# A change to a kernel

A Trainium2 kernel in Tile. Each change is traced through the code before it is run; then its result is given, and at the end why.

## The inputs

From the reference program:

~~~python
kernel_name = 'mk_conv_preact_d4_conv_nhwc128_35ac63'
~~~

The reference program's inputs, by name, type and shape:

~~~text
x: float32 [4, 56, 56, 128]
L0_conv_wq: float32 [128, 128]
L0_conv_bq: float32 [128]
L0_conv_wk: float32 [128, 128]
L0_conv_bk: float32 [128]
L0_conv_wv: float32 [128, 128]
L0_conv_bv: float32 [128]
L0_conv_wo: float32 [128, 128]
L0_conv_bo: float32 [128]
L0_conv_w1: float32 [128, 512]
L0_conv_b1: float32 [512]
L0_conv_w2: float32 [512, 128]
L0_conv_b2: float32 [128]
L0_conv_g1: float32 [128]
L0_conv_be1: float32 [128]
L0_conv_g2: float32 [128]
L0_conv_be2: float32 [128]
L1_conv_We: float32 [128, 256]
L1_conv_be: float32 [128]
L1_conv_Wn: float32 [128, 256]
L1_conv_bn: float32 [128]
L2_conv_wK: float32 [2, 1, 32, 16, 16, 2]
L2_conv_wKs: float32 [32, 1]
L2_conv_bKs: float32 [32]
L2_conv_wQ: float32 [2, 1, 32, 16, 16, 2]
L2_conv_wQs: float32 [32, 1]
L2_conv_bQs: float32 [32]
L2_conv_wV: float32 [2, 1, 32, 16, 16, 2]
L2_conv_wVs: float32 [32, 1]
L2_conv_bVs: float32 [32]
L2_conv_wP: float32 [2, 32, 1, 32, 32, 2]
L2_conv_wPs: float32 [1, 32]
L2_conv_bPs: float32 [1]
L2_conv_wM0: float32 [2, 1, 1, 32, 32, 2]
L2_conv_wM0s: float32 [1, 1]
L2_conv_bM0s: float32 [1]
L2_conv_wM1: float32 [2, 1, 1, 32, 32, 2]
L2_conv_wM1s: float32 [1, 1]
L2_conv_bM1s: float32 [1]
L2_conv_norm_g: float32 [6]
L2_conv_norm_b: float32 [6]
L3_conv_W: float32 [128, 128, 3, 1]
L3_conv_b: float32 [128]
~~~

## The kernel

This version passes the check below. Parts that the changes do not touch are left out, as marked.

~~~python
import math
from contextlib import ExitStack
import numpy as np
import concourse.bacc as bacc
import concourse.bass as bass
import concourse.tile as tile
from concourse import mybir
from concourse.bass_utils import run_bass_kernel_spmd
F32 = mybir.dt.float32
AF = mybir.ActivationFunctionType
ALU = mybir.AluOpType
AX = mybir.AxisListType
PSUM = bass.MemoryType.PSUM
DRAM = bass.MemoryType.DRAM
P = 128
B = 4
HH = 56
TOK = HH * HH
NB = 448
NBLK = TOK // NB
WIN = 49
NPAIR = TOK // (2 * WIN)
KC = 112
NKC = TOK // KC
HEADS = 32
def bc(ap, axis, n):
    ap = ap.unsqueeze(axis)
    shape = list(ap.shape)
    shape[axis] = n
    return ap.to_broadcast(shape)
def blk(j):
    return slice(j * NB, (j + 1) * NB)
class Env:
    pass
def host_constants():
    f = np.float32
    c = {}
    c["ident"] = np.eye(P, dtype=f)
    c["g4"] = np.kron(np.eye(P // 4), np.full((4, 4), 0.25)).astype(f)
    m = np.full((98, 98), -1e30, f)
    m[:49, :49] = 0
    m[49:, 49:] = 0
# ... lines 43 to 55 stand in the diff
    nc.vector.tensor_scalar_mul(k.nident, k.ident, -1.0)
    k.ones = pool.tile([P, P], F32, name="c_ones")
    nc.vector.memset(k.ones, 1.0)
    k.ones_c = pool.tile([P, P], F32, name="c_ones_c")
    nc.vector.memset(k.ones_c, 1.0 / P)
    k.centre = pool.tile([P, P], F32, name="c_centre")
    nc.vector.tensor_scalar_add(k.centre, k.ident, -1.0 / P)
    k.ones_px = pool.tile([P, P], F32, name="c_ones_px")
    nc.vector.memset(k.ones_px, 1.0 / (HH * P))
    k.eps = pool.tile([P, 1], F32, name="c_eps")
    nc.vector.memset(k.eps, 1e-5)
def l0_host(i):
    f = np.float32
    w = {n: i["L0_conv_" + n] for n in ("wq", "wk", "wv", "wo", "w1")}
    for n in ("bq", "bk", "bv", "bo", "b2", "g1", "be1", "g2", "be2"):
        w[n] = i["L0_conv_" + n].reshape(P, 1)
    w["b1"] = i["L0_conv_b1"].reshape(4, P).T
    w["w2"] = i["L0_conv_w2"].reshape(4, P, P).transpose(1, 0, 2)
    for n in "qk":
        wt = np.zeros((P, 2, P), f)
        bt = np.zeros((P, 2), f)
        for p in range(2):
            for j in range(2):
                h = 2 * p + j
                wt[:, p, 64 * j:64 * j + 32] = i["L0_conv_w" + n][:, 32 * h:32 * h + 32]
                bt[64 * j:64 * j + 32, p] = i["L0_conv_b" + n][32 * h:32 * h + 32]
        if n == "k":
            bt[32] = 1.0
            bt[96] = 1.0
        w["w" + n + "2"] = wt
        w["b" + n + "2"] = bt
    return {"w0_" + n: v for n, v in w.items()}
def load_weights(k, pool, I, prefix, w=None, only=None, but=(), queue=None):
    w = w or Env()
    for n, ap in I.items():
        if n.startswith(prefix) and (only is None or n[len(prefix):] in only) and n[len(prefix):] not in but:
            t = pool.tile(list(ap.shape), F32, name="t_" + n)
            (queue or k.nc.sync).dma_start(t, ap)
            setattr(w, n[len(prefix):], t)
    return w
def window_order(x):
    x = np.roll(x, (-3, -3), (1, 2)).reshape(B, 8, 7, 8, 7, P)
    return x.transpose(0, 5, 1, 3, 2, 4).reshape(B, P, TOK)
def group_norm_stats(k, pool, psum, xt, tag):
    nc = k.nc
    st = pool.tile([P, NBLK, 6], F32, tag=tag + "st", name="gn_st")
    for j in range(NBLK):
        nc.vector.bn_stats(st[:, j, :], xt[:, blk(j)])
    mv = pool.tile([P, 2], F32, tag=tag + "mv", name="gn_mv")
    nc.vector.bn_aggr(mv, st.rearrange("p a b -> p (a b)"))
    ps = psum.tile([P, 512], F32, tag="mm", name="gn_ps")
    nc.tensor.matmul(ps[:, 0:1], k.g4, mv[:, 0:1], start=True, stop=True)
    mr = pool.tile([P, 2], F32, tag=tag + "mr", name="gn_mr")
    nc.vector.tensor_copy(mr[:, 0:1], ps[:, 0:1])
    t = pool.tile([P, 1], F32, tag=tag + "t", name="gn_t")
    nc.vector.tensor_sub(t, mv[:, 0:1], mr[:, 0:1])
    nc.vector.tensor_mul(t, t, t)
    nc.vector.tensor_add(t, t, mv[:, 1:2])
    ps2 = psum.tile([P, 512], F32, tag="mm", name="gn_ps2")
    nc.tensor.matmul(ps2[:, 0:1], k.g4, t, start=True, stop=True)
    nc.scalar.activation(t, ps2[:, 0:1], AF.Sqrt, bias=k.eps)
    nc.vector.reciprocal(mr[:, 1:2], t)
    return mr
def apply_norm(k, out, xt, mr):
    k.nc.vector.tensor_scalar(out, xt, mr[:, 0:1], mr[:, 1:2], ALU.subtract, ALU.mult)
def layer_norm(k, pool, psum, src, dst, g, be):
    nc = k.nc
    for j0 in range(0, NBLK, 4):
        js = list(range(j0, min(j0 + 4, NBLK)))
        n = 32 * len(js)
        pv = psum.tile([P, 512], F32, tag="acc", name="ln_pv")
        for q, j in enumerate(js):
            pm = psum.tile([P, 512], F32, tag="mm", name="ln_pm")
            nc.tensor.matmul(pm[:, :NB], k.ones_c, src[:, blk(j)], start=True, stop=True)
            nc.vector.tensor_sub(dst[:, blk(j)], src[:, blk(j)], pm[:, :NB])
            sq = pool.tile([P, NB], F32, tag="sq", name="ln_sq", bufs=2)
            nc.scalar.activation(sq, dst[:, blk(j)], AF.Square)
            nc.tensor.matmul(pv[32 * q:32 * q + 32, :NB], k.ones_c[:, 0:32], sq, start=True, stop=True)
        r = pool.tile([P, NB], F32, tag="rs", name="ln_r", bufs=2)
        nc.scalar.activation(r[:n], pv[:n, :NB], AF.Sqrt, bias=k.eps[:n])
# ... lines 136 to 151 left out
def window_attention(k, w, xw, xf):
    nc, tc = k.nc, k.tc
    scale = 1.0 / math.sqrt(32.0)
    with ExitStack() as es:
        big = es.enter_context(tc.tile_pool(name="w_big", bufs=1))
# ... lines 157 to 178 left out
        for p0 in range(0, NPAIR, 4):
# ... lines 180 to 187 left out
            mask = bc(bc(k.wmask, 1, 4), 1, 4)
# ... lines 189 to 199 left out
            for i in range(4):
                pt = psum.tile([P, 4, P], F32, tag="acc", name="w_pt")
                for h in range(4):
                    nc.tensor.transpose(pt[:T2, h, :T2], sm[:, h, i, :], k.ident[:T2, :T2])
# ... lines 204 to 213 left out
def fast_windows(k, w, xw, xf, mr):
    nc, tc = k.nc, k.tc
    scale = 1.0 / math.sqrt(32.0)
    heads = [slice(32 * h, 32 * h + 32) for h in range(4)]
    halves = [slice(0, 64), slice(64, P)]
    N = 8 * WIN
    NG = TOK // N
    BUFS = 3
    with ExitStack() as es:
        big = es.enter_context(tc.tile_pool(name="w_big", bufs=1))
# ... lines 224 to 228 left out
        for i in range(BUFS):
# ... lines 230 to 241 left out
            fixed.append((xg, kT, qd, vd, pT))
# ... lines 243 to 262 left out
        def score(g):
# ... lines 264 to 271 left out
            nc.scalar.activation(pT[:, :16 * WIN].rearrange("p (a n) -> p a n", a=2), ss[:, :, :8 * WIN], AF.Exp,
                                 scale=scale, bias=k.wkeys)
# ... lines 274 to 288 left out
        def turn(g):
            o = outs.pop(g)
            pt = bank()
            for a in range(2):
                for par in range(2):
                    nc.tensor.transpose(pt[:, (2 * a + par) * P:(2 * a + par + 1) * P],
                                        o[:, a, par].rearrange("p h d -> p (h d)"), k.ident)
# ... lines 296 to 310 left out
def global_attention(k, w, xf):
    nc, tc = k.nc, k.tc
    scale = 1.0 / math.sqrt(32.0)
    with ExitStack() as es:
        big = es.enter_context(tc.tile_pool(name="a_big", bufs=1))
# ... lines 316 to 323 left out
        for j in range(NBLK):
            for p in range(2):
                pm = psum.tile([P, 512], F32, tag="mm", name="a_pk")
                nc.tensor.matmul(pm[:, :NB], w.wk2[:, p, :], h1[:, blk(j)], start=True, stop=True)
                evac(k, 1, ka[:, p, blk(j)], pm[:, :NB], w.bk2[:, p:p + 1])
                pm = psum.tile([P, 512], F32, tag="mm", name="a_pq")
                nc.tensor.matmul(pm[:, :NB], w.wq2[:, p, :], h1[:, blk(j)], start=True, stop=True)
                for i in range(2):
                    o = slice(64 * i, 64 * i + 64)
                    evac(k, i, qa[o, p, i, blk(j)], pm[o, :NB], w.bq2[o, p:p + 1])
# ... lines 334 to 387 left out
def fast_attention(k, w, xf):
    nc, tc = k.nc, k.tc
    scale = 1.0 / math.sqrt(32.0)
    heads = [slice(32 * h, 32 * h + 32) for h in range(4)]
    half = (slice(0, 64), slice(64, 128))
    with ExitStack() as es:
        big = es.enter_context(tc.tile_pool(name="f_big", bufs=1))
# ... lines 395 to 399 left out
        with tc.tile_pool(name="f_ln", bufs=2) as lk, tc.tile_pool(name="f_ps0", bufs=2, space=PSUM) as psum, \
# ... lines 401 to 403 left out
            for j in range(NBLK + 2):
# ... lines 405 to 410 left out
                if j < 2:
                    continue
# ... lines 413 to 456 left out
        def flush(all_=False):
# ... lines 458 to 460 left out
            while late and (all_ or late[0][0] < n):
                _, f, *a = late.pop(0)
                if f is finish:
                    a.append(bank(n % 2))
                    n += 1
                f(*a)
        with tc.manual_schedule(engines={mybir.EngineType.PE}):
            for j in range(NBLK):
# ... lines 469 to 472 left out
                while t < 96:
# ... lines 474 to 482 left out
                    while 4 * (done + 1) <= t:
                        sums(j, done, acc)
                        late.append((n + 2, values, j, done, po, None))
# ... lines 486 to 494 left out
                late.append((n + 2, values, j, 24, po, p24))
                late.append((n + 2, nc.scalar.copy, raw, po[:, :NB]))
                late.append((n + 3, finish, j, raw, acc, p24))
# ... lines 498 to 504 left out
def centre(k, pool, centred, src, squares, j):
    nc = k.nc
    nc.tensor.matmul(centred, k.centre, src, start=True, stop=True)
    squares[j] = pool.tile([P, centred.shape[1]], F32, tag="sq", name="n_sq")
    nc.scalar.activation(squares[j], centred, AF.Square)
def inverse_deviation(k, pool, psum, squares, bufs=2):
    nc = k.nc
    n = squares.shape[1]
# ... lines 513 to 518 left out
def attention_bias(k, w, pool):
    nc = k.nc
    with k.tc.tile_pool(name="b_ps", bufs=1, space=PSUM) as psum:
# ... lines 522 to 525 left out
        for f in range(4):
            nc.tensor.matmul(ps[:, 4 + f:5 + f], w.w1[:, f * P:(f + 1) * P], w.be2, start=True, stop=True)
        for n, t, g in (("fq", w.wq, w.g1), ("fk", w.wk, w.g1), ("fv", w.wv, w.g1), ("f1", w.w1, w.g2)):
            f = pool.tile(list(t.shape), F32, name="w_" + n)
            nc.vector.tensor_scalar_mul(f, t, g)
            setattr(w, n, f)
        for i, (n, bias) in enumerate((("bvo", w.bo), ("fbq", w.bq), ("fbk", w.bk), ("fbv", w.bv))):
            f = pool.tile([P, 1], F32, name="w_" + n)
            nc.vector.tensor_add(f, ps[:, i:i + 1], bias)
            setattr(w, n, f)
# ... lines 536 to 540 left out
def norm_steps(k, x, b, wk, psum):
# ... lines 542 to 549 left out
    nc.tensor.matmul(ps[:, 0:1], k.g4, mv[:, 0:1], start=True, stop=True)
# ... lines 551 to 556 left out
    nc.tensor.matmul(ps[:, 1:2], k.g4, t[:, 0:1], start=True, stop=True)
# ... lines 558 to 565 left out
def input_norms(k, x, pool, wk, psum, between):
# ... lines 567 to 601 left out
    nc.tensor.matmul(pt[0:1, :P], top, k.ident, start=True, stop=True)
    nc.vector.tensor_reduce(k.longest, pt[0:1, :P], AX.X, ALU.max)
def score_bounds(k, w, bounds, wk, psum, limits=(76.0, 64.0)):
    nc = k.nc
    ps = psum.tile([1, 2, 2, 2, P], F32, tag="z_p", name="z_p", bufs=1)
    for layer in range(2):
        for i, (wt, bias) in enumerate(((w.wq, w.bq), (w.wk, w.bk))):
# ... lines 609 to 617 left out
            nc.tensor.matmul(ps[:, layer, i, 1, :], bias, k.ident, start=not layer, stop=True)
    yield
    for layer in range(2):
# ... lines 621 to 623 left out
        bounds.append((both, limits[layer]))
# ... lines 625 to 631 left out
def scores_are_small(k, bounds, pool, wk):
# ... lines 633 to 644 left out
    nc.vector.tensor_scalar(k.small, top, math.sqrt(32.0), None, ALU.is_lt)
    return nc.values_load(k.small[0:1, 0:1], min_val=0, max_val=1)
def mlp(k, w, xf, xw, x1, st):
    nc, tc = k.nc, k.tc
    N = 8 * WIN
    with ExitStack() as es:
        big = es.enter_context(tc.tile_pool(name="m_big", bufs=1))
# ... lines 652 to 654 left out
        parts = [slice(wi * N, (wi + 1) * N) for wi in range(8)]
# ... lines 656 to 664 left out
        for wi in range(9):
            if wi < 8:
                pc = psum.tile([P, 512], F32, tag="mm", name="m_pc", bufs=4)
                centre(k, wk, pc[:, :N], xf[:, parts[wi]], squares, wi)
                nc.scalar.copy(y[:, parts[wi]], pc[:, :N])
            if wi:
                yb = y[:, parts[wi - 1]]
                nc.vector.tensor_mul(yb, yb, inverse_deviation(k, wk, psum, squares.pop(wi - 1), 8))
        ahead = hidden(parts[0])
        for wi, ts in enumerate(parts):
            hT = ahead
            if wi < 7:
                ahead = hidden(parts[wi + 1])
            po = psum.tile([P, 512], F32, tag="acc", name="m_po")
            for f in range(4):
                nc.tensor.matmul(po[:, :N], w.w2[:, f, :], hT[:, f, :], start=(f == 0), stop=(f == 3))
# ... lines 681 to 692 left out
def edge_layer(k, w, x1, st):
# ... lines 694 to 697 left out
    with ExitStack() as es:
        big = es.enter_context(tc.tile_pool(name="e_big", bufs=1))
# ... lines 700 to 726 left out
        def output(j, rest, sums):
            po = psum.tile([P, 512], F32, tag="mm", name="e_po")
            nc.tensor.matmul(po[:, :NB], w.Wn[:, 0, :], xg[:, blk(j)], start=True, stop=False)
            nc.tensor.matmul(po[:, :NB].rearrange("p (l n) -> p l n", l=8), w.nWn, bc(rest, 2, HH),
# ... lines 731 to 736 left out
        with tc.manual_schedule(engines={mybir.EngineType.PE, mybir.EngineType.Activation, mybir.EngineType.DVE}):
# ... lines 738 to 741 left out
            for j in range(NBLK):
                pa, a, c = ready.pop(j)
                acc = psum.tile([P, 4, 512], F32, name="e_acc", bufs=1)
                rest = wk.tile([P, 8], F32, name="e_rest")
                at = {"d": 0, "p": nd}
                for g, e in enumerate(EDGE_TURNS):
# ... lines 748 to 757 left out
                    for q in range(4):
                        for r, o in enumerate(quarters):
                            nc.tensor.matmul(acc[quarters[q], r, :NB], k.ident[o, o],
# ... lines 761 to 768 left out
                    if g == 9:
                        nc.vector.tensor_reduce(rest, c[:, :, 0:nd], AX.X, ALU.add)
                sums = wk.tile([P, 4, NB], F32, name="e_sums")
                nc.scalar.copy(sums, acc[:, :, :NB])
                last = j, rest, sums
                project(j + 2)
            finish(last[0], output(*last))
def edge_weights(k, w, pool):
    for n, t in (("nbe", w.be), ("nbn", w.bn), ("nWn", w.Wn[:, 1, :])):
        r = pool.tile(list(t.shape), F32, name="e_" + n)
        k.nc.vector.tensor_scalar_mul(r, t, -1.0)
        setattr(w, n, r)
def l1_host(i):
    We, Wn = i["L1_conv_We"], i["L1_conv_Wn"]
    W2 = Wn[:, P:].T.reshape(4, 1, 32, P)
    return {
        "w1_W1": We[:, :P].T, "w1_W2": We[:, P:].T, "w1_be": i["L1_conv_be"].reshape(P, 1),
        "w1_Wn": Wn.T.reshape(2, P, P).transpose(1, 0, 2), "w1_bn": i["L1_conv_bn"].reshape(P, 1),
        "w1_Wnq": np.broadcast_to(W2, (4, 4, 32, P)).reshape(4, P, P).transpose(1, 0, 2),
# ... lines 788 to 795 left out
def l2_constants():
    f = np.float32
# ... lines 798 to 801 left out
    def fh(freqs, scale):
        t = 2 * np.pi * np.outer(h, freqs) / 56
        x = [np.concatenate([np.cos(t), -np.sin(t)], 1), np.concatenate([np.sin(t), np.cos(t)], 1)]
        n = len(freqs)
        ix = [np.concatenate([-m[:, n:], m[:, :n]], 1) for m in x]
        return np.stack([np.stack(x, 1), np.stack(ix, 1)], 1) * scale
    def pad(m):
        return np.concatenate([m, np.zeros(m.shape[:-1] + (64 - m.shape[-1],))], -1)
    s = math.sqrt(ND) / NPIX
# ... lines 811 to 814 left out
    sym[:28, :28] = (np.eye(28) + neg) / 2
    sym[28:56, 28:56] = (np.eye(28) - neg) / 2
    def stacked(m):
        o = np.zeros((2, 64) + m.shape[2:])
        o[:, :56] = np.moveaxis(m, 1, 0)
        return o.reshape((P,) + m.shape[2:])
    c["fs"] = np.stack([stacked(pad(fh(RS, v)).transpose(0, 2, 1, 3).reshape(56, 2, P))
                        for v in (s, s * math.sqrt(2))], 1)
    fr = [stacked(pad(fh(RR, v))[:, 0]) for v in (s * math.sqrt(2), s)]
# ... lines 824 to 826 left out
    c["fv"] = np.concatenate([v, np.zeros((8,) + v.shape[1:]), v, np.zeros((8,) + v.shape[1:])])
    t = 2 * np.pi * np.outer(np.arange(56), h) / 56
    c["gh"] = np.stack([np.concatenate([np.cos(t), -np.sin(t)]), np.concatenate([np.sin(t), np.cos(t)])], 1)
    a = 2 * np.pi * np.outer(np.arange(32), w) / 128
    ck = np.where(np.arange(32) == 0, 1.0, 2.0)[:, None]
    c["gw"] = np.concatenate([ck * np.cos(a), -ck * np.sin(a)] * 2)
    c["gv"] = np.concatenate([ck ** 0.5 * np.cos(a), -ck ** 0.5 * np.sin(a)] * 2)
# ... lines 834 to 839 left out
    c["qm"] = m.reshape(P, 4)
# ... lines 841 to 846 left out
    c["qm4"] = m.reshape(P, 5)
    return {n: np.ascontiguousarray(v, f) for n, v in c.items()}
def l2_host(i):
    f = np.float32
    g = {n[len("L2_conv_"):]: v for n, v in i.items() if n.startswith("L2_conv_")}
    w = {}
    def every(v):
        return np.broadcast_to(v, (P,) + v.shape)
# ... lines 855 to 857 left out
    for x, n in enumerate("QK"):
        v = g["w" + n][:, 0]
        v = np.concatenate([v[0][:, :12], v[1]], 1).transpose(1, 3, 2, 0)
# ... lines 861 to 867 left out
        j = list(RS).index(42)
# ... lines 869 to 873 left out
    at = [list(RS).index(r) for r in (12, 13, 40, 41)]
# ... lines 875 to 879 left out
    w["qk4"] = apart.reshape(P, 2, 2, 2, HEADS)
    def rows_of(v):
        v = v.transpose((0, 2, 3, 1) + tuple(range(4, v.ndim)))
        v = v.reshape((2, 60) + v.shape[3:])
        return np.concatenate([v, np.zeros((2, 4) + v.shape[2:], f)], 1).reshape((P,) + v.shape[2:])
    w["qk"] = rows_of(main)
    w["qkr"] = rows_of(back)
    w["qks"] = every(np.stack([g["wQs"][:, 0], g["wKs"][:, 0]]))
    ws = np.stack([g["wQs"][:, 0], g["wKs"][:, 0]]).reshape(2, 2, 2, 8).transpose(2, 0, 1, 3).reshape(2, 1, 2, 16)
    w["qksh"] = np.broadcast_to(ws, (2, 64, 2, 16)).reshape(P, 2, 16)
    def by_head(v):
        v = v[ORDER].reshape(2, 16, 56, 4, 8, 2).transpose(3, 0, 1, 5, 4, 2)
        return v.reshape(P, 2, 8, 56)
    def rows(v):
        return np.concatenate([v[0][:, :24], v[1]], 1)
    v = np.zeros((HEADS, 56, 32, 2), f)
    v[:, :16, :16], v[:, 40:, :16] = g["wV"][0, 0], g["wV"][1, 0]
    w["V"] = by_head(v)
    w["Vrev"] = by_head(v[:, -np.arange(56) % 56])[:32, :, 0]
# ... lines 899 to 904 left out
    w["eye"] = np.eye(HH, dtype=f)
# ... lines 906 to 909 left out
    for n in ("M0", "M1"):
        m = rows(g["w" + n][:, :, 0])[0].transpose(0, 2, 1).copy()
        m[0, :, 0] = 0
        w[n] = np.concatenate([m, m])
        w[n + "rev"] = w[n][np.r_[-np.arange(56) % 56, -np.arange(56) % 56], :, 0]
    w["ms"] = every(np.concatenate([g[n].ravel() for n in ("wM0s", "bM0s", "wM1s", "bM1s")]))
    return {"w2_" + n: v for n, v in w.items()}
def normed_images(k, w, st, b, pools, x2d, xad, ready):
# ... lines 918 to 938 left out
    nc.tensor.matmul(ps[:, 0:1], k.g4, mv[:, 0:1], start=True, stop=True)
# ... lines 940 to 953 left out
    nc.tensor.matmul(ps[:, 1:2], k.g4, t1, start=True, stop=True)
# ... lines 955 to 1045 left out
def value_weights(k, I, w, dd):
    nc, tc = k.nc, k.tc
    with ExitStack() as es:
        wk = es.enter_context(tc.tile_pool(name="d_wk", bufs=1))
        load_weights(k, wk, I, "w2_", w, ("V", "Vrev", "P"))
        half = wk.tile([32, 2, HH], F32, name="d_half")
        nc.vector.tensor_add(half[:, 0, :], w.V[0:32, 0, 0, :], w.Vrev[:, 0, :])
        nc.vector.tensor_sub(half[:, 1, :], w.V[0:32, 1, 0, :], w.Vrev[:, 1, :])
        nc.vector.tensor_scalar_mul(w.V[0:32, :, 0, :], half, 0.5)
        m = wk.tile([P, 8, HH], F32, name="d_m")
        nc.vector.tensor_scalar_add(m, w.V[:, 0], w.pvh[:, 1:2])
# ... lines 1057 to 1059 left out
        nc.vector.tensor_mul(t, w.P[:, 1], w.V[:, 1])
# ... lines 1061 to 1063 left out
        nc.vector.tensor_mul(t2, w.P[:, 0], w.V[:, 1])
        nc.vector.tensor_add(d[:, 1], d[:, 1], t2)
        f = wk.tile([P, 3, 8, HH], F32, name="d_f")
        for ri in range(2):
            flat = d[:, ri].rearrange("p c r -> p (c r)")
            nc.vector.scalar_tensor_tensor(flat, w.V[:, ri].rearrange("p c r -> p (c r)"), w.pvh[:, 0:1], flat,
# ... lines 1070 to 1074 left out
def score_weights(nc, pool, qk, qkr, qks, m, out):
    for x in range(2):
        col0 = qk[:, x, :, 0, :]
        nc.vector.tensor_add(col0[:, 0], col0[:, 0], qkr[:, x, 0])
        nc.vector.tensor_sub(col0[:, 1], col0[:, 1], qkr[:, x, 1])
# ... lines 1080 to 1082 left out
        if qk.shape[3] > 1:
            s = pool.tile([P, HEADS], F32, tag="s", name="q_skip")
            nc.vector.tensor_scalar_mul(s, qks[:, x], m[:, 1:2])
            rest = qk[:, x, 0, 1:, :]
            nc.vector.tensor_add(rest, rest, bc(s, 1, rest.shape[1]))
    t = pool.tile([P] + list(out.shape[2:]), F32, tag="t", name="q_t")
    for n, (i, op) in enumerate(((1, ALU.add), (0, ALU.subtract))):
        nc.vector.tensor_mul(out[:, n], qk[:, 0, 0], qk[:, 1, n])
        nc.vector.tensor_mul(t, qk[:, 0, 1], qk[:, 1, i])
        nc.vector.tensor_tensor(out[:, n], out[:, n], t, op)
def attention_weights(k, I, w, st):
    nc, tc = k.nc, k.tc
    with ExitStack() as es:
        big = es.enter_context(tc.tile_pool(name="q_big", bufs=1))
        wk = es.enter_context(tc.tile_pool(name="q_wk", bufs=2))
        load_weights(k, big, I, "w2_", w, ("qk", "qkr", "qk4"))
        g = big.tile([P, 2, 16, HEADS], F32, name="q_g")
        score_weights(nc, wk, w.qk, w.qkr, w.qks, k.qm, g)
        g4 = big.tile([P, 2, 1, HEADS], F32, name="q_g4")
        score_weights(nc, wk, w.qk4[:, :, 0].rearrange("p x r (c h) -> p x r c h", c=1), w.qk4[:, :, 1], w.qks, k.qm4, g4)
        nc.vector.tensor_scalar_mul(g4[:, 1], g4[:, 1], k.qm4[:, 4:5])
# ... lines 1104 to 1115 left out
        with tc.tile_pool(name="q_ps0", bufs=2, space=PSUM) as psum:
# ... lines 1117 to 1127 left out
        with tc.tile_pool(name="q_ps", bufs=1, space=PSUM) as psum:
            for bp in range(2):
# ... lines 1130 to 1134 left out
                def add(u, x, rows, b2, start=False, stop=False):
                    for hb in range(4):
                        for i in range(2):
                            if b2 is None or b2 == i:
                                o = halves[i] if rows is None else rows
# ... lines 1140 to 1152 left out
                for b2 in range(2):
                    b = 2 * bp + b2
                    for n in range(2):
                        u = wk.tile([P, HEADS, HH], F32, tag="u0", name="q_u4", bufs=3)
                        nc.vector.tensor_mul(u, bc(Tp[:, n, b, :HH], 1, HEADS), bc(g4[:, n, 0, :], 2, HH))
# ... lines 1158 to 1165 left out
                nc.scalar.activation(scf, scf, AF.Exp, scale=1.0 / math.sqrt(ND))
# ... lines 1167 to 1170 left out
        with tc.tile_pool(name="q_ps1", bufs=2, space=PSUM) as psum:
            at = st.AT.rearrange("p (i f) b t -> p b i f t", f=2)
            for b in range(B):
                for i0 in range(0, 8, 4):
                    pt = psum.tile([P, 4, P], F32, name="q_pt")
                    for i in range(4):
                        ii = 2 * (i0 + i)
                        nc.tensor.transpose(pt[:112, i, :], sc[:, b, ii:ii + 2, :].rearrange("p h s -> p (h s)"), k.ident)
                    for i in range(4):
                        copy(k, i, at[:, b, i0 + i], pt[:112, i, :].rearrange("p (f t) -> p f t", f=2)[:, :, :at.shape[4]])
            eye = big.tile([112, 16, HH], F32, name="q_eye")
            fold = big.tile([112, HH], F32, name="q_fold")
            nc.sync.dma_start(fold[:HH], I["w2_eye"])
            nc.sync.dma_start(fold[HH:], I["w2_eye"])
            nc.gpsimd.tensor_mul(eye, bc(fold, 1, 16), bc(pv, 2, HH))
            pa = psum.tile([P, 2, 64], F32, name="q_pa")
            nc.vector.memset(st.AbT, 0.0)
            for b2 in range(2):
                o = slice(64 * b2, 64 * b2 + HH)
                for hp in range(16):
                    nc.tensor.matmul(pa[o], eye[:, hp, :], st.AT[:, hp, b2::2, :], start=(hp == 0), stop=(hp == 15))
# ... lines 1192 to 1257 left out
def attended_rows(k, st, yd):
    nc, tc = k.nc, k.tc
    with tc.tile_pool(name="r_wk", bufs=1) as wk, tc.tile_pool(name="r_ps", bufs=4, space=PSUM) as psum:
        for bp in range(2):
            yr = wk.tile([112, 2, 2, 32, 28], F32, name="r_y")
            for c0 in range(0, 32, 4):
                pt = psum.tile([P, 4, P], F32, name="r_pt")
                for i in range(4):
                    nc.tensor.transpose(pt[:112, i, :], st.y[:, bp, c0 + i].rearrange("p i r -> p (i r)"), k.ident)
# ... lines 1267 to 1270 left out
def mix_images(k, st, wk, psum, xad, xm):
    nc = k.nc
    halves = (slice(0, HH), slice(64, 64 + HH))
    parts = [(bp, w0) for bp in range(2) for w0 in range(0, P, 16)]
    loaded = {}
    def load(u):
        if u < len(parts):
            bp, w0 = parts[u]
            loaded[u] = xs = wk.tile([P, 16, HH], F32, name="x_xs", bufs=2)
            for b2, o in enumerate(halves):
                nc.scalar.dma_start(xs[o], xad[2 * bp + b2, w0:w0 + 16].rearrange("w t h -> t w h"))
# ... lines 1282 to 1296 left out
    for o in halves:
        nc.vector.tensor_add(mix[o], mix[o], bc(k.ident[o, o], 1, 2))
# ... lines 1299 to 1305 left out
    for u, (bp, w0) in enumerate(parts):
# ... lines 1307 to 1315 left out
        for i, o in enumerate(halves):
            nc.scalar.copy(ev[o].rearrange("p b w h -> p b (w h)"), po[o, :, :NB])
            for b2 in range(2):
                w2 = w0 + 8 * i
                nc.scalar.dma_start(xm[2 * bp + b2, w2:w2 + 8].rearrange("w t h -> t w h"), ev[o, b2])
CONV_WEIGHTS = ("M0", "M0rev", "M1", "M1rev", "ms", "nb")
def conv_weights(k, w, pool):
    nc = k.nc
    for m, rev in ((w.M0, w.M0rev), (w.M1, w.M1rev)):
# ... lines 1325 to 1327 left out
        nc.vector.tensor_scalar_mul(m[:, :, 1:], m[:, :, 1:], math.sqrt(2.0))
    inv = 1.0 / math.sqrt(HH + HH - 2)
# ... lines 1330 to 1332 left out
    nc.vector.tensor_add(w.Wr[:, 1, :], w.Wr[:, 1, :], k.ident)
# ... lines 1334 to 1343 left out
def sample_output(k, w, st, b, pools, x2d, xm, yd, out):
    nc = k.nc
    big, wk, psum = pools
    def flat(t):
# ... lines 1348 to 1352 left out
    def by_parity(t):
        return t.rearrange("p (t q) -> p q t", q=2) if len(t.shape) == 2 else t.rearrange("p (t q) h -> p q t h", q=2)
# ... lines 1355 to 1368 left out
    def images(y, mat):
# ... lines 1370 to 1396 left out
    def weighted(z, m, dc=None):
        y = big.tile([112, 2, 32, 28], F32, tag="y", name="o_y", bufs=3)
        s2 = wk.tile([112, 2, 2, 28], F32, tag="s2y", name="o_s2y")
        for i in range(2):
            cs = slice(16 * i, 16 * i + 16)
            ts = []
            for x in range(2):
# ... lines 1404 to 1412 left out
                if dc is not None and i == 0 and x == 0:
                    nc.vector.tensor_scalar_mul(dc, pd[0:1, :, 0:28], w.nms[0:1])
                ts.append(t)
# ... lines 1416 to 1437 left out
    for j, ts, pd in images(y, k.gw):
# ... lines 1439 to 1470 left out
    for j, ts, pd in images(y, k.gv):
# ... lines 1472 to 1486 left out
    for j, ts, pd in images(y, k.gv):
# ... lines 1488 to 1491 left out
        if j == 1:
            yield
    f5 = factor(over_w(s2), w.ng[:, 5:6], "f5")
    yield
    gs = wk.tile([P, NBLK, 6], F32, tag="gs", name="o_gs")
    for j in range(NBLK):
        tj = a0[:, 8 * j:8 * j + 8, :]
        nc.gpsimd.tensor_mul(tj, tj, bc(f5[:, 8 * j:8 * j + 8], 2, HH))
        nc.vector.scalar_tensor_tensor(flat(x)[:, blk(j)], flat(a0)[:, blk(j)], w.bo, flat(x)[:, blk(j)], ALU.add, ALU.add)
        nc.vector.bn_stats(gs[:, j, :], flat(x)[:, blk(j)])
    yield
    mr = group_norm_factors(k, wk, bank, gs)
    nc.vector.tensor_mul(mr[:, 0:1], mr[:, 0:1], mr[:, 1:2])
    nc.vector.tensor_scalar_mul(mr[:, 0:1], mr[:, 0:1], -1.0)
    nc.gpsimd.memset(a[:, 0, :], 0.0)
    nc.gpsimd.memset(a[:, HH + 1, :], 0.0)
    n = a[:, 1:HH + 1, :]
    nc.scalar.activation(n, x, AF.Identity, bias=mr[:, 0:1], scale=mr[:, 1:2])
    nl = wk.tile([P, HH + 2], F32, tag="nl", name="o_nl")
    nc.vector.tensor_reduce(nl, a, AX.X, ALU.add)
    na = wk.tile([P, 3, HH], F32, tag="na", name="o_na")
    nc.vector.tensor_reduce(na[:, 1, :], n.rearrange("p l a -> p a l"), AX.X, ALU.add)
    nc.vector.tensor_sub(na[:, 0, :], na[:, 1, :], n[:, HH - 1, :])
    nc.vector.tensor_sub(na[:, 2, :], na[:, 1, :], n[:, 0, :])
    ps = bank()
    for t in range(3):
        nc.tensor.matmul(ps[:, 0:HH], w.W[:, t, :], nl[:, t:t + HH], start=(t == 0), stop=(t == 2))
    for t in range(3):
        nc.tensor.matmul(ps[:, HH:2 * HH], w.W[:, t, :], na[:, t, :], start=(t == 0), stop=(t == 2))
    s12 = wk.tile([P, 2, HH], F32, tag="s12", name="o_s12")
    nc.vector.tensor_scalar_add(s12[:, 0, :], ps[:, 0:HH], w.bs)
    nc.vector.tensor_copy(s12[:, 1, :], ps[:, HH:2 * HH])
    o = big.tile([P, HH, HH], F32, tag="t", name="o_o")
    nc.gpsimd.tensor_add(o, bc(s12[:, 0, :], 2, HH), bc(s12[:, 1, :], 1, HH))
    yield
    for j0 in range(0, NBLK, 2):
        m = min(2, NBLK - j0)
        pd = banks()
        for i in range(m):
            for t in range(3):
                at = (j0 + i) * NB + t * HH
                nc.tensor.matmul(pd[:, i, :NB], w.Wr[:, t, :], flat(a)[:, at:at + NB], start=(t == 0), stop=(t == 2))
        js = slice(j0 * NB, (j0 + m) * NB)
        oj = flat(o)[:, js]
        o2 = oj.rearrange("p (i x) -> p i x", i=m)
        nc.vector.tensor_add(o2, o2, pd[:, :m, :NB])
        nc.scalar.activation(oj, oj, AF.Relu)
        nc.gpsimd.tensor_add(oj, oj, flat(x)[:, js])
        nc.sync.dma_start(out[b].rearrange("p l a -> p (l a)")[:, js], oj)
        if j0 == 2:
            yield
    yield
def group_norm_factors(k, pool, bank, st):
    nc = k.nc
    mv = pool.tile([P, 2], F32, tag="mv", name="gf_mv")
    nc.vector.bn_aggr(mv, st.rearrange("p a b -> p (a b)"))
    ps = bank()
    nc.tensor.matmul(ps[:, 0:1], k.g4, mv[:, 0:1], start=True, stop=True)
    mr = pool.tile([P, 2], F32, tag="mr", name="gf_mr")
    nc.vector.tensor_copy(mr[:, 0:1], ps[:, 0:1])
    t = pool.tile([P, 1], F32, tag="gt", name="gf_t")
    nc.vector.tensor_sub(t, mv[:, 0:1], mr[:, 0:1])
    nc.vector.tensor_mul(t, t, t)
    nc.vector.tensor_add(t, t, mv[:, 1:2])
    ps = bank()
    nc.tensor.matmul(ps[:, 0:1], k.g4, t, start=True, stop=True)
    nc.scalar.activation(t, ps[:, 0:1], AF.Sqrt, bias=k.eps)
    nc.vector.reciprocal(mr[:, 1:2], t)
    return mr
def outputs(k, w, st, x2d, xm, yd, out):
    tc = k.tc
    with ExitStack() as es:
        pools = [es.enter_context(tc.tile_pool(name=n, bufs=2)) for n in ("o_big", "o_wk")]
        pools.append(es.enter_context(tc.tile_pool(name="o_ps", bufs=2, space=PSUM)))
        samples = [sample_output(k, w, st, b, pools, x2d, xm, yd, out) for b in range(B)]
        turn, live = 0, []
        while samples or live:
            if samples and turn % 10 == 0:
                live.append(samples.pop(0))
            live = [g for g in live if next(g, 0) is None]
# ... lines 1572 to 1578 stand in the diff
        dp = es.enter_context(tc.tile_pool(name="dram", bufs=1, space=DRAM))
        x2d = dp.tile([B, P, HH, HH], F32, name="x2d")
        xad = dp.tile([B, P, HH, HH], F32, name="xad")
        yd = dp.tile([B, 112, 2, 32, 28], F32, name="yd")
        xm = dp.tile([B, P, HH, HH], F32, name="xm")
        x1s = ExitStack()
        x1p = x1s.enter_context(tc.tile_pool(name="x1p", bufs=1, side="right"))
        x1w = x1p.tile([P, HH + 1, HH], F32, name="x1")
        x1 = x1w[:, :HH, :]
        dd = dp.tile([3, 4, 2, 16, NB], F32, name="dd")
        l2p = es.enter_context(tc.tile_pool(name="l2", bufs=1))
        with tc.tile_pool(name="w01", bufs=1) as wp, tc.tile_pool(name="io", bufs=1) as io:
            xw = io.tile([P, TOK], F32, name="xw")
            with ExitStack() as pre:
                xs = pre.enter_context(tc.tile_pool(name="i_x", bufs=B - 1))
# ... lines 1594 to 1605 stand in the diff
                                                              mybir.EngineType.DVE}))
                bounds = []
                def between():
                    yield
                    yield from score_bounds(k, w0, bounds, wk, psum)
                    attention_bias(k, w0, wp)
                    edge_weights(k, w1, wp)
                input_norms(k, x, wp, wk, psum, between())
                small_scores = scores_are_small(k, bounds, wp, wk)
            def first_layers(windows, attention, x, to, loaded=False):
                if not loaded:
                    nc.sync.dma_start(xw, x)
                xf = io.tile([P, TOK], F32, name="xf")
                windows(k, w0, xw, xf)
                attention(k, w0, xf)
                st = io.tile([P, 9, 6], F32, name="x1_st")
                mlp(k, w0, xf, xw, x1, st)
                edge_layer(k, w1, x1, st)
                nc.sync.dma_start(to, x1)
            with tc.If(small_scores > 0) as small:
                for b in range(B):
                    first_layers(lambda *a: fast_windows(*a, k.mr[:, b, :]), fast_attention, I["x"][b], x2d[b],
                                 loaded=b == 0)
            with small.Else():
                with tc.For_i(0, B, 1) as b:
                    first_layers(window_attention, global_attention, I["x"][bass.ds(b, 1)].rearrange("b p t -> (b p) t"),
                                 x2d[bass.ds(b, 1)].rearrange("b p l n -> (b p) l n"))
        l3p = es.enter_context(tc.tile_pool(name="l3", bufs=1))
        load_weights(k, l3p, I, "w3_", w2)
        load_weights(k, l3p, I, "w2_", w2, only=CONV_WEIGHTS)
        st = Env()
        st.x1, st.last = x1w, B - 1
        st.norm = l3p.tile([P, B, 2, HH], F32, name="norm")
        st.AbT = l3p.tile([P, 2, HH], F32, name="AbT")
        st.dc = l3p.tile([1, B, 2, 28], F32, name="dc")
        with tc.tile_pool(name="xh", bufs=1) as xp:
            st.xh = xp.tile([112, B, 2, 32, HH], F32, name="xh")
            st.AT = xp.tile([112, 16, B, 64], F32, name="AT")
            with tc.tile_pool(name="sp", bufs=1) as sp:
                st.S = sp.tile([P, 2, 16, 64], F32, name="S")
                st.iS = sp.tile([P, 2, 16, 64], F32, name="iS")
                st.R = sp.tile([P, 2, 17, 64], F32, name="R")
                st.apart = dp.tile([8, 16, B, 64], F32, name="apart")
                spectra(k, w2, st, x2d, xad)
                x1s.close()
                value_weights(k, I, w2, dd)
                attention_weights(k, I, w2, st)
            ys = ExitStack()
            rp = ys.enter_context(tc.tile_pool(name="y", bufs=1, side="right"))
            st.y = rp.tile([P, 2, 32, 2, HH], F32, name="y")
            attend(k, st, dd, xad, xm)
        attended_rows(k, st, yd)
        ys.close()
        conv_weights(k, w2, l2p)
        outputs(k, w2, st, x2d, xm, yd, out)
def kernel(**inputs):
    i = {n: np.asarray(v) for n, v in inputs.items()}
    arrays = {"in_x": window_order(i["x"])}
# ... lines 1664 to 1677 stand in the diff
~~~

## The check

Each version is built for the chip and then run in the instruction-level simulator with its race detector on. The run must end, and the outputs must be finite and agree with the reference within bounds. A version can fail by a data race, a semaphore race, a deadlock, NaN or inf, wrong values, a read of memory that it has not written, or a refusal by the build. The simulator fills memory that was never written with NaN and refuses most reads of bytes that still belong to an earlier tile. Tile gives a tile its slot at its first write; tiles of one tag take their slots in the order in which the code first writes them, while other ready work may be reordered; a deadlock over slots is found when the kernel is built.

## Change 1, to the kernel above

~~~diff
--- before.py
+++ after.py
@@ -43,13 +43,40 @@
     c["wmask"] = m
     c["wkeys"] = np.where(np.arange(P) % 64 < 49, 0.0, -1e4).astype(f)[:, None]
     return c
-STARTING = ("ident", "g4", "wmask", "wkeys")
-def load_consts(k, pool, C, queue=None):
-    queue = queue or k.nc.sync
-    for name, ap in C.items():
-        t = pool.tile(list(ap.shape), F32, name="c_" + name)
-        queue.dma_start(t, ap)
-        setattr(k, name, t)
+def pack_of(n):
+    if n.startswith("const_"):
+        return "shared" if n[6:] in ("ident", "g4", "wmask", "wkeys") else "images"
+    if n.startswith("in_w0_"):
+        return "edge" if n[6:] in ("wq2", "bq2", "wk2", "bk2") else "first"
+    if n.startswith("in_w1_"):
+        return "edge"
+    if n.startswith("in_w2_") and n[6:] not in ("V", "Vrev", "P", "qk", "qkr", "qk4", "eye") + CONV_WEIGHTS:
+        return "images"
+    return None
+def pack(arrays):
+    rest, parts, places = {}, {}, {}
+    for n, a in arrays.items():
+        p = pack_of(n)
+        if p is None:
+            rest[n] = a
+            continue
+        flat = a.reshape(len(a), -1)
+        c = sum(f.shape[1] for f in parts.setdefault(p, []))
+        parts[p].append(np.pad(flat, ((0, P - len(a)), (0, 0))))
+        places.setdefault(p, []).append((n, a.shape, c))
+    return {**rest, **{"pack_" + p: np.concatenate(f, 1) for p, f in parts.items()}}, places
+def load_pack(k, pool, pack, owners):
+    ap, places = pack
+    t = pool.tile(list(ap.shape), F32, name="t_pack")
+    k.nc.sync.dma_start(t, ap)
+    for n, shape, c in places:
+        v = t[:shape[0], c:c + math.prod(shape[1:])]
+        if len(shape) > 2:
+            dims = ["d%d" % i for i in range(1, len(shape))]
+            v = v.rearrange("p (%s) -> p %s" % (" ".join(dims), " ".join(dims)), **dict(zip(dims, shape[1:])))
+        for prefix, owner in owners:
+            if n.startswith(prefix):
+                setattr(owner, n[len(prefix):], v)
 def make_consts(k, pool):
     nc = k.nc
     k.nident = pool.tile([P, P], F32, name="c_nident")
@@ -1572,7 +1599,7 @@
             turn += 1
 def l3_host(i):
     return {"w3_W": i["L3_conv_W"][:, :, :, 0].transpose(1, 2, 0), "w3_b": i["L3_conv_b"].reshape(P, 1)}
-def build(k, C, I, out):
+def build(k, packs, I, out):
     nc, tc = k.nc, k.tc
     with ExitStack() as es:
         cp = es.enter_context(tc.tile_pool(name="const", bufs=1))
@@ -1594,12 +1621,10 @@
                 x = [xw] + [xs.tile([P, TOK], F32, name="i_x") for _ in range(B - 1)]
                 for b in range(B):
                     nc.sync.dma_start(x[b], I["x"][b])
-                load_consts(k, cp, {n: C[n] for n in STARTING}, nc.scalar)
+                w0, w1, w2 = Env(), Env(), Env()
+                for pool, name in ((cp, "shared"), (wp, "first"), (wp, "edge"), (l2p, "images")):
+                    load_pack(k, pool, packs[name], (("const_", k), ("in_w0_", w0), ("in_w1_", w1), ("in_w2_", w2)))
                 make_consts(k, cp)
-                w0 = load_weights(k, wp, I, "w0_", queue=nc.scalar)
-                w1 = load_weights(k, wp, I, "w1_")
-                load_consts(k, l2p, {n: C[n] for n in C if n not in STARTING})
-                w2 = load_weights(k, l2p, I, "w2_", but=("V", "Vrev", "P", "qk", "qkr", "qk4", "eye") + CONV_WEIGHTS)
                 wk = pre.enter_context(tc.tile_pool(name="i_wk", bufs=2))
                 psum = pre.enter_context(tc.tile_pool(name="i_ps", bufs=2, space=PSUM))
                 pre.enter_context(tc.manual_schedule(engines={mybir.EngineType.PE, mybir.EngineType.Activation,
@@ -1664,14 +1689,15 @@
     for host in (l0_host, l1_host, l2_host, l3_host):
         arrays.update({"in_" + n: v for n, v in host(i).items()})
     arrays.update({"const_" + n: v for n, v in {**host_constants(), **l2_constants()}.items()})
-    arrays = {n: np.ascontiguousarray(v) for n, v in arrays.items()}
+    arrays, places = pack(arrays)
+    arrays = {n: np.ascontiguousarray(v, np.float32) for n, v in arrays.items()}
     nc = bacc.Bacc("TRN2", target_bir_lowering=False, num_devices=1)
     aps = {n: nc.dram_tensor(n, a.shape, mybir.dt.from_np(a.dtype), kind="ExternalInput").ap() for n, a in arrays.items()}
     out = nc.dram_tensor("out", (B, P, HH, HH), F32, kind="ExternalOutput").ap()
     with tile.TileContext(nc) as tc:
         k = Env()
         k.nc, k.tc = nc, tc
-        build(k, {n[6:]: a for n, a in aps.items() if n.startswith("const_")},
+        build(k, {p: (aps["pack_" + p], places[p]) for p in places},
               {n[3:]: a for n, a in aps.items() if n.startswith("in_")}, out)
     r = run_bass_kernel_spmd(nc, [arrays], core_ids=[0])
     return r.results[0]["out"].transpose(0, 2, 3, 1)
~~~

### Trace

1. Hunks, in diff order.
   - `load_consts` and `STARTING` go. `pack_of` and `pack` (host) and `load_pack` (device) come in.
   - `build(k, packs, I, out)` takes packs in place of constants.
   - In `build`, four `load_pack` calls replace two `load_consts` and three `load_weights` calls. The pools touched are `cp`, `wp` twice, and `l2p`. All four DMAs go on `nc.sync`.
   - In `kernel`, arrays are packed, cast to float32, and handed over as `(aps["pack_" + p], places[p])`.

2. Host packing. For `in_w0_wq` of shape (128, 128), `a.reshape(len(a), -1)` gives (128, 128). For `in_w0_w2` of (128, 4, 128) it gives (128, 512). For `const_wmask` of (98, 98), `np.pad(flat, ((0, P - len(a)), (0, 0)))` adds 30 zero rows. The offset `c` is computed before the append, so it is the sum of the earlier widths: the first member gets 0 and the second gets the first's width. `CONV_WEIGHTS` is defined further down the module but is read only at call time. Offsets and shapes are consistent.

3. Device views. `t[:shape[0], c:c + math.prod(shape[1:])]` is [128, 512] for `w2`. The rearrange splits it as `p (d1 d2) -> p d1 d2` with d1=4, d2=128, row-major as the host flattened it. For `bq`, (128, 1), the product is 1 and the view is [128, 1]. For `wmask` the view starts at partition 0 and spans 98 partitions. Padding rows are never in a view. Dim 0 of every view keeps the row step and the later dims stay inside the row, which is what the Trainium skill asks of an SBUF operand (SBUF page). Does the prefix loop name attributes rightly? `in_w0_wq` gives `w0.wq`, `const_ident` gives `k.ident`, `in_w1_Wn` gives `w1.Wn`. They match the readers.

4. Are any arrays lost? `pack_of` returns None for `in_x`, `in_w3_*`, and the `in_w2_` names V, Vrev, P, qk, qkr, qk4, eye and `CONV_WEIGHTS`. These stay in `rest` under their `in_` names. `load_weights(k, l3p, I, "w3_", w2)`, `only=CONV_WEIGHTS`, `("V", "Vrev", "P")`, `("qk", "qkr", "qk4")` and `I["w2_eye"]` therefore still find theirs. `Env()` objects w0, w1, w2 exist before the loads.

5. Slots of the packs. The line is `t = pool.tile(list(ap.shape), F32, name="t_pack")`, with no `tag` and no `bufs`. What tag does it get? The kernel settles this by its own use. `load_weights` makes many tiles at one call site, in one variable `t`, in pools with `bufs=1`, and tells them apart only by `name="t_" + n`; all of them stay live together. So neither the variable nor the call site can be the sharing key: the name is. Conversely `r_pt` is allocated 16 times under one name in a PSUM pool of `bufs=4` (each one bank, and there are eight banks), so equal names do share slots. Hence equal names in one pool, with no `tag` and no `bufs` of their own, share its `bufs` slots.

6. Applied to the four calls, run by hand:
   - `(cp, "shared")`: first `t_pack` in pool `const`. It is alone there.
   - `(wp, "first")`: first `t_pack` in pool `w01`, which is `tc.tile_pool(name="w01", bufs=1)`. It takes the only slot.
   - `(wp, "edge")`: second `t_pack` in pool `w01`, same tag, one slot. Its DMA must wait until the "first" tile is released.
   - `(l2p, "images")`: first `t_pack` in pool `l2`. It is alone there.
   So the tile with wq, wk, wv, wo, w1, w2, g1, b2 and the rest, and the tile with wq2, wk2 and all of layer 1, compete for one slot. Before the change these had distinct names and so distinct slots.

7. When is "first" released? Its release depends on all its accessors. Among these are `score_bounds` (`w.wq`, `w.bq`), `attention_bias` (`nc.vector.tensor_scalar_mul(f, t, g)` with `w.w1` and `w.g2`), and `mlp`, whose matmul `nc.tensor.matmul(po[:, :N], w.w2[:, f, :], ...)` runs inside `first_layers` for every b = 0..3, and again in the Else loop. The last reader is therefore inside the conditional, far after the DMA for "edge" is issued in program order.

8. Can "edge" simply be written late? Its readers say no.
   - `edge_weights(k, w1, wp)` reads `w.be`, `w.bn`, `w.Wn` in `between()`, before the `tc.If`. The views belong to the edge tile, so these need its DMA.
   - In `first_layers`, `edge_layer(k, w1, x1, st)` for b=0 reads `w.Wn[:, 0, :]` in a matmul.
   - `mlp` for b=1 rewrites the single `x1` that `edge_layer` of b=0 reads, and that mlp reads `w.w2` from "first".

   The chain: the edge DMA waits for the release of "first". That waits for mlp of b=1 (and 2, 3), and mlp of b=1 follows edge_layer of b=0. That in turn needs the edge DMA. Also, `edge_weights` must run before the If, whose contents form one unit holding the last readers of "first". The cycle closes in two ways, and no reordering breaks it.

9. Could the slot be reused unsafely instead, giving a stale read? Tile gives a slot at the first write and makes the later tile wait for the earlier one's release, so the result is a wait that cannot be met. The build looks for such a cycle over slots.

10. Remaining places. Queue moves from `nc.scalar` to `nc.sync` only alter the issuing engine; readers depend on the tile. `make_consts` reads `k.ident` from the "shared" view, written by a DMA ahead of it. The float32 cast leaves float32 data alone and matches the F32 tiles. Every pack is 128 partitions with contiguous rows. Nothing here fails.

11. Weighing. Packing arithmetic, names and views hold. The fault is the constant name `"t_pack"` used twice in `w01` with `bufs=1`, while both tiles must be live together through `first_layers`. It is certain on every schedule and comes before anything runs. The forecast is a deadlock over slots, found when the kernel is built.

Verdict before the run: it deadlocks (chance of passing: 5 in 100).

### Result

The version deadlocked.

~~~text
DeadlockException: Deadlock detected!
Tile t_pack_93 (needed by I-94, InstDMACopy from kernel.py::71) is waiting for a slot of tag 't_pack' (without tag= or offset=, a tile's tag is its name) of pool 'w01' (bufs=1); all of that tag's slots are held by t_pack_91.
If the tiles on a line above must be live at the same time, raise bufs= for their tag or give some of them another tag.
  line 1697, in kernel: with tile.TileContext(nc) as tc:
~~~

## Trying a fix

Steps 5 to 8 found this fault: `t_pack_93` is the "edge" pack, the second `t_pack` in `w01`, and `t_pack_91` is the "first" pack holding the only slot at bufs=1. Both must live together, so each pack needs its own tag, which a distinct name supplies.

~~~diff
--- before.py
+++ after.py
@@ -66,7 +66,7 @@
         places.setdefault(p, []).append((n, a.shape, c))
     return {**rest, **{"pack_" + p: np.concatenate(f, 1) for p, f in parts.items()}}, places
-def load_pack(k, pool, pack, owners):
+def load_pack(k, pool, name, pack, owners):
     ap, places = pack
-    t = pool.tile(list(ap.shape), F32, name="t_pack")
+    t = pool.tile(list(ap.shape), F32, name="t_pack_" + name)
     k.nc.sync.dma_start(t, ap)
     for n, shape, c in places:
@@ -1624,5 +1624,5 @@
                 w0, w1, w2 = Env(), Env(), Env()
                 for pool, name in ((cp, "shared"), (wp, "first"), (wp, "edge"), (l2p, "images")):
-                    load_pack(k, pool, packs[name], (("const_", k), ("in_w0_", w0), ("in_w1_", w1), ("in_w2_", w2)))
+                    load_pack(k, pool, name, packs[name], (("const_", k), ("in_w0_", w0), ("in_w1_", w1), ("in_w2_", w2)))
                 make_consts(k, cp)
                 wk = pre.enter_context(tc.tile_pool(name="i_wk", bufs=2))
~~~

The tags become `t_pack_first` and `t_pack_edge`, so `w01` gives each pack a slot and the edge DMA waits for no release. The packs hold about the same columns as the separate tiles did, so space should suffice. The remaining risk is a second fault that the build stopped short of, such as a wrong view or an array missing from its pack; the trace's arithmetic on both speaks against it. Chance of passing: 88 in 100.

The patched version passed the check.

The run confirms that the build finds slots for both packs and that the packed arrays that it reads give right values in the simulator; the patched version was not run on a chip. The patch cures the fault and adds no order, and it gives up no part of the change. Pools `const` and `l2` each load one pack, so their new tag names were not needed, and no other printed call needs mending.

## Why change 1 failed

A tile without `tag=` or `offset=` takes its name as its tag, and tiles of one tag that pass no `bufs=` of their own share the pool's `bufs` slots; the message states the first half. A slot passes on only after the last use of the tile that holds it. Before the change, `load_weights` used `name="t_" + n`, which gave each weight in `w01` a tag of its own, so `bufs=1` was enough.

On a chip. The build stops while the instructions are being ordered, so no program exists and nothing reaches a chip.

The trace in hindsight. Steps 5 and 6 decided it: the name as the sharing key, then two `t_pack` tiles in `w01` against `bufs=1`. The run of change 1 bears out the tag, the pool and the slot count, and settles step 9's question: the build stops on the wait and no slot is reused. The step 8 chain through `x1` was not needed, since `edge_weights` before the If already closes the cycle; that chain rests in part on left-out lines of `mlp` and `edge_layer`, and the message does not print it. The packing and views of steps 2 to 4 are borne out, where the run reads them, by the patched version, which keeps them and passes.

To carry over. When separate loads with distinct tile names are merged into a helper with one fixed name, check each pool that the helper is called on more than once: untagged tiles of one name that pass no `bufs=` of their own share its `bufs` slots, so count how many must be live together.
